# A change to a kernel

A Trainium2 kernel in raw Bass for eight cores. Each change is traced through the code before it is run; then its result is given, and at the end why.

## The inputs

The reference program's inputs, by name, type and shape, before any split over the cores:

~~~text
L0_attn_x: float32 [4, 2048, 256]
L0_attn_in_proj_w: float32 [128, 256]
L0_attn_log_decay: float32 [64]
L0_attn_frequency: float32 [64]
L0_attn_coupling: float32 [4, 16, 16]
L0_attn_out_proj_w: float32 [256, 128]
L0_attn_gate_w: float32 [256, 256]
L0_attn_gate_b: float32 [256]
L0_attn_n1_g: float32 [256]
L0_attn_n1_b: float32 [256]
L0_attn_n2_g: float32 [256]
L0_attn_n2_b: float32 [256]
L0_attn_mlp_w1: float32 [1024, 256]
L0_attn_mlp_b1: float32 [1024]
L0_attn_mlp_w2: float32 [256, 1024]
L0_attn_mlp_b2: float32 [256]
L0_ffn_ln_gamma: float32 [256]
L0_ffn_ln_beta: float32 [256]
L0_ffn_fc1_q: int32 [256, 1024]
L0_ffn_fc1_scales: float32 [2, 1024]
L0_ffn_fc1_bias: float32 [1024]
L0_ffn_fc2_q: int32 [1024, 256]
L0_ffn_fc2_scales: float32 [8, 256]
L0_ffn_fc2_bias: float32 [256]
~~~

## The kernel

This version passes the check below. Parts that the changes do not touch are left out, as marked.

~~~python
from contextlib import ExitStack
import concourse.bass as bass
from concourse import mybir
F32 = mybir.dt.float32
F32R = mybir.dt.float32r
BF16 = mybir.dt.bfloat16
I32 = mybir.dt.int32
ALU = mybir.AluOpType
ACT = mybir.ActivationFunctionType
P = 128
CORES = 8
EPS = 1e-5
# ... lines 13 to 16 left out
COLUMNS = (("n1_g", 2), ("n1_b", 2), ("n2_g", 2), ("n2_b", 2), ("gamma", 2), ("beta", 2), ("log_decay", 1),
           ("frequency", 1), ("b1", 8), ("fb1", 8), ("has_past", 1))
LATER_ROWS = ("mlp_b2", "fc2_b")
def build(nc, D, K2, M, TOKENS):
    K = K2 // 2
    KT, MT = D // P, M // P
    W = 256
    ST = W // P
    NG = TOKENS // W
    PT = TOKENS // P
    C = W
    CT = C // P
    NCH = TOKENS // C
    HALF = PT // 2
    TAB = C + NCH
    RING = 3
    SLOTS = MT // 2
    NCOL = sum(n for _, n in COLUMNS)
# ... lines 35 to 39 left out
    cols_d = din("cols", [P, NCOL])
    gain_rows_d = din("gain_rows", [P, D])
    later_rows_d = din("later_rows", [len(LATER_ROWS), D])
    gate_row_d = din("gate_row", [1, D])
    const_d = din("const", [P, 4, P])
    win_d = din("win", [P, KT, K2])
    win_rows_d = din("win_rows", [P, 2, D])
    wgate_d = din("wgate", [P, KT, D])
    wout_d = din("wout", [P, D])
    coup_d = din("coup", [P, P])
    w1_d = din("w1", [P, KT, M])
    w2_d = din("w2", [P, MT, D])
# ... lines 52 to 55 left out
    out_d = nc.dram_tensor("out", [P, NG * ST, D], F32, kind="ExternalOutput").ap()
    with ExitStack() as ctx:
        def sb(name, shape, dt=F32):
# ... lines 59 to 65 stand in the diff
        fdown_hi, fdown_lo = (sb(f"fdown_{h}", [P, MT, D], F32R) for h in ("hi", "lo"))
        win_raw, wgate_raw = sb("win_raw", [P, KT, K2])[:, :, :], sb("wgate_raw", [P, KT, D])[:, :, :]
        wup_raw, wdown_raw = sb("wup_raw", [P, KT, M])[:, :, :], sb("wdown_raw", [P, MT, D])[:, :, :]
        fup_raw, fdown_raw = wup_raw, wdown_raw
        wout_raw = sb("wout_raw", [P, D])
        coup = sb("coup_sb", [P, P])
        scales = sb("scales", [P, KT * M])
        const = sb("const_sb", [P, 4, P])
        ident, to_real, to_imag, swap = (const[:, k, :] for k in range(4))
        cols_sb = sb("cols_sb", [P, NCOL])
        gain_rows = sb("gain_rows_sb", [P, D])
        bias_sums = sb("bias_sums", [P, 2, 2])
        later_rows = sb("later_rows_sb", [P, len(LATER_ROWS), D])
        gate_row = sb("gate_row_sb", [1, D])
        gate_rest = sb("gate_rest", [1, 2, D])
        gate_parts = sb("gate_parts", [1, 3, D], BF16)
        gate_three = sb("gate_three", [3, D], BF16)
# ... lines 83 to 92 left out
        cos_t, sin_t = sb("cos_t", [P, TAB]), sb("sin_t", [P, TAB])
        spiral_tab = sb("spiral_tab", [P, NCH * C])
        spiral = [spiral_tab[:, c * C:(c + 1) * C] for c in range(NCH)]
# ... lines 96 to 105 left out
        past = sb("past", [P, PT, D])
        win_rows = sb("win_rows_sb", [P, 2, D])
        x_in = sb("x_in", [P, NG, ST, D])
        rows_g = sb("rows_g", [P, NG, ST, D])
        x2n = sb("x2n", [P, 2, ST, D])
        xT = sb("xT", [P, 2, KT, W])
        x1T_hi, x1T_lo = (sb(f"x1T_{h}", [P, 2, KT, W], F32R) for h in ("hi", "lo"))
        yT_hi, yT_lo = (sb(f"yT_{h}", [P, 2, KT, W], F32R) for h in ("hi", "lo"))
        turned_in = sb("turned_in", [P, NG, W])
        swing = sb("swing", [P, W])
        back = sb("back", [P, 2, 2, W])
        scanned = sb("scanned", [P, 2, W])
        gate = sb("gate", [P, NG, ST, D])
        past_flat = past[:, :, :].rearrange("p t d -> p (t d)")
        hid = past_flat[:, 0:2 * RING * W].rearrange("p (b m n) -> p b m n", b=RING, n=W)
        plain_T = past_flat[:, 2 * RING * W:(2 * RING + KT) * W].rearrange("p (k n) -> p k n", n=W)
# ... lines 122 to 126 left out
        hid_hi, hid_lo = (sb(f"hid_{h}", [P, RING, 2, W], F32R) for h in ("hi", "lo"))
        HALVES = ((slice(0, K), slice(K, K2)), (slice(K, K2), slice(0, K)))
# ... lines 129 to 141 left out
                    sb(f"{name}_{k}", [P, tiles]) for k in ("part", "ratio", "shift", "sums", "squares"))
                self.minus_mean = self.mv[:, :, 0]
        st_x, st_1, st_2, st_y, st_z = ([Stat(f"s{k}{g}", ST) for g in range(NG)] for k in "x12yz")
        st_p = [Stat(f"sp{h}", HALF) for h in range(2)]
        idle_rows = sb("idle_rows", [P, W], mybir.dt.bfloat16)
        minus_half = sb("minus_half", [P, HALF])
# ... lines 148 to 151 left out
        ps_T = ps("ps_T", [P, KT, W])
        ps_gate = ps("ps_gate", [P, ST, D])
        ps_beta_bank = ps("ps_beta", [P, 2, W])
        ps_out = ps("ps_out", [P, ST, D])
# ... lines 156 to 168 left out
        ps_coupled = ps_acc[:, 1, 0, :]
# ... lines 170 to 172 left out
        cols_in, gain_rows_in, later_rows_in, gate_row_in, const_in, win_in, wgate_in = (
            sem(n) for n in ("cols_in", "gain_rows_in", "later_rows_in", "gate_row_in", "const_in", "win_in", "wgate_in"))
        win_rows_in, wout_in, coup_in, w1_in, w2_in = (
            sem(n) for n in ("win_rows_in", "wout_in", "coup_in", "w1_in", "w2_in"))
        q1_in, q2_in, s1_in, s2_in, stored = (sem(n) for n in ("q1_in", "q2_in", "s1_in", "s2_in", "stored"))
        pool_made, weighted, half_made = (sem(n) for n in ("pool_made", "weighted", "half_made"))
        freq_split, angles_made, tables_arg, powers_made, cos_made, sin_made, half_sine = (
            sem(n) for n in ("freq_split", "angles_made", "tables_arg", "powers_made", "cos_made", "sin_made",
                             "half_sine"))
        tanh_made, offset_made, rows_centred = sem("tanh_made"), sem("offset_made"), sem("rows_centred")
# ... lines 183 to 188 stand in the diff
        wup_hid, wup_lod, wdown_hid, wdown_lod = (sem(n) for n in ("wup_hid", "wup_lod", "wdown_hid", "wdown_lod"))
        dequantised, ffn_hid, ffn_lod = sem("dequantised"), sem("ffn_hid"), sem("ffn_lod")
        offsets_read = sem("offsets_read")
# ... lines 192 to 194 left out
        dve_step, idle_made = sem("dve_step"), sem("idle_made")
        var_made, factor_made, inner_made = sem("var_made"), sem("factor_made"), sem("inner_made")
        xn_done, beta_ps, rot_in, turned, gate_ps, gate_done, out_ps, gated = (
            sem(n) for n in ("xn_done", "beta_ps", "rot_in", "turned", "gate_ps", "gate_done", "out_ps", "gated"))
        x1_shift = sem("x1_shift")
        x_shift, y_shift, x2n_done, x1b_done, yn_done, y_moved, zb_done = (
            sem(n) for n in ("x_shift", "y_shift", "x2n_done", "x1b_done", "yn_done", "y_moved", "zb_done"))
        T_ps, T_hid, T_lod = sem("T_ps"), sem("T_hid"), sem("T_lod")
# ... lines 203 to 206 left out
        last_acc, last_var, last_factor, last_out = (
            [sem(f"{n}{t}") for t in range(ST)] for n in ("last_acc", "last_var", "last_factor", "last_out"))
        PHASES = [("mlp", 0), ("mlp", 1), ("mlp", 2), ("ffn", 0), ("mlp", 3), ("ffn", 1), ("ffn", 2), ("ffn", 3)]
        Q = SLOTS * len(PHASES)
# ... lines 211 to 266 stand in the diff
        TURN = order_of(TENSOR, ("turn_x", "turn_x1", "turn_y"))
        plain = sorted(n for (turn, _), n in TURN.items() if turn != "turn_x")
        def low_before(n):
            return sum(k < n for k in plain)
        LOW = {step: low_before(n) + 1 for step, n in TURN.items() if n in plain}
# ... lines 272 to 277 left out
        def _(sp):
            def load_x(g):
                sp.dma_start(x_in[:, g, :, :], x_d[g]).then_inc(x_loaded[g], 16)
# ... lines 281 to 307 stand in the diff
            sp.wait_ge(turn_made, NCH - 1)
            sp.wait_ge(spiral_made, 1)
            sp.dma_start(scales[:, :].rearrange("p (k m) -> p k m", m=M), s1_d.partition_broadcast(P)).then_inc(
# ... lines 311 to 323 left out
        def _(pool):
# ... lines 325 to 335 left out
            def factor(variance, st):
                pool.wait_ge(var_made, VARIANCE[variance])
                nc.gpsimd.tensor_tensor(st.r, st.var[:, 0, :], minus_half[:, 0:st.r.shape[1]],
                                        ALU.pow).then_inc(factor_made, 1)
            def x_factor(g):
                factor(("x_variance", g), st_x[g])
            def past_factor(h):
# ... lines 343 to 348 stand in the diff
                factor(("half_result", g), st_y[g])
            def z_factor(g):
                factor(("result", g), st_z[g])
# ... lines 352 to 354 left out
            def x_inner(g):
# ... lines 356 to 405 left out
            def finish(g):
                pool.wait_ge(z_scaled, g + 1)
                nc.gpsimd.tensor_tensor(rows_g[:, g, :, :], rows_g[:, g, :, :], x_in[:, g, :, :],
                                        ALU.add).then_inc(out_done, 1)
            def last_z_factor(t):
                st = st_z[NG - 1]
# ... lines 412 to 418 stand in the diff
                        low_wdown=low_wdown, low_ffn=low_ffn, halve_offset=halve_offset, mlp_offset=mlp_offset,
                        low_hidden=low_hidden, finish=finish, split_gate_row=split_gate_row, weight_rows=weight_rows)
# ... lines 421 to 423 left out
        def _(pe):
            def three(dst, w_hi, w_lo, a_hi, a_lo, start, stop, **kw):
                nc.tensor.matmul(dst, w_hi, a_hi, start=start, stop=False, **kw)
# ... lines 427 to 433 stand in the diff
                for _ in range(IDLE.get((name, n), 0)):
                    nc.tensor.matmul(dst, idle_rows[:, 0:P], idle_rows[:, :], start=True, stop=True)
            def warm_in_gate(n):
# ... lines 437 to 440 left out
            def turn_rows(name, g, src, ready, count):
# ... lines 442 to 446 left out
                for k in range(KT):
                    for t in range(ST):
                        last = nc.tensor.transpose(ps_T[:, k, t * P:(t + 1) * P], src[:, t, k * P:(k + 1) * P],
                                                   ident)
                last.then_inc(T_ps, 1)
# ... lines 452 to 458 stand in the diff
            def beta(g):
# ... lines 460 to 469 left out
            def gate_product(g):
# ... lines 471 to 481 left out
                for t in range(ST):
                    last = nc.tensor.matmul(ps_gate[:, t, :], ones_three[:, :], gate_three[:, :], start=False, stop=True,
                                            skip_group_check=True)
                last.then_inc(gate_ps, 1)
            def out(g):
# ... lines 487 to 489 left out
                else:
# ... lines 491 to 499 stand in the diff
                pe.wait_ge(win_in, 16)
                for k in range(KT):
                    pair = cols_sb[:, first_col["n1_g"] + k:first_col["n1_b"] + k + 1:KT]
# ... lines 503 to 547 left out
            def up(q):
# ... lines 549 to 552 left out
                else:
                    w_hi, w_lo, a_hi, a_lo, turn = fup_hi, fup_lo, yT_hi, yT_lo, "turn_y"
                if q >= 2:
                    pe.wait_ge(slot_read, q - 1)
                if s == 0:
                    keep_busy("up", q, hidden(q, 0))
                    if kind == "ffn":
# ... lines 560 to 566 stand in the diff
                    pe.wait_ge(T_lod, len(LOW))
# ... lines 568 to 573 stand in the diff
                    if q == Q - 1:
                        last.then_inc(last_up, 1)
# ... lines 576 to 601 left out
            todo = dict(warm_in_gate=warm_in_gate, warm_in_slot=warm_in_slot,
                        turn_x=turn_x, turn_x1=turn_x1, turn_y=turn_y, beta=beta, gate_product=gate_product, out=out,
# ... lines 604 to 609 stand in the diff
            pe.wait_ge(low_done, Q - 1)
            for q, t in ((Q - 3, 0), (Q - 3, 1), (Q - 2, 0), (Q - 1, 0), (Q - 2, 1), (Q - 1, 1)):
# ... lines 612 to 618 left out
        def _(act):
            def scaled(dst, src, scale=1.0, bias=0.0):
                return nc.scalar.activation(dst, src, ACT.Identity, scale=scale, bias=bias)
# ... lines 622 to 639 left out
            def norm_x(g):
                act.wait_ge(x_shift, g)
                norm(rows_g[:, g, :, :], x_in[:, g, :, :], st_x[g], xn_done)
# ... lines 643 to 650 stand in the diff
            def move_last(_):
                act.wait_ge(yn_done, NG)
                for t in range(ST):
                    last = scaled(x_in[:, NG - 1, t, :], x_in[:, NG - 1, t, :], 1.0, st_2[NG - 1].shift[:, t:t + 1])
                last.then_inc(y_moved, 1)
            def move_x(g):
# ... lines 657 to 663 left out
            def plain_rows(turn, g, gain, offset):
                n = TURN[turn, g]
                act.wait_ge(T_ps, n)
                if LOW[turn, g] > 1:
                    act.wait_ge(T_lod, LOW[turn, g] - 1)
                for k in range(KT):
                    last = scaled(plain_T[:, k, :], ps_T[:, k, :], col(gain, k), col(offset, k))
# ... lines 671 to 676 stand in the diff
                if g == 0:
                    act.wait_ge(past_ps, NCH)
                plain_rows("turn_x1", g, "n2_g", "n2_b")
            def high_x1(g):
# ... lines 681 to 720 left out
            def high_wup(k):
                act.wait_ge(w1_in, 16)
                scaled(wup_hi[:, k, :], wup_raw[:, k, :]).then_inc(wup_hid, 1)
            def high_wdown(k):
                act.wait_ge(w2_in, 16)
# ... lines 726 to 731 stand in the diff
                if k < KT:
                    dst, src = fup_hi[:, k, :], fup_raw[:, k, :]
# ... lines 734 to 736 left out
            def gate_tanh(g):
                act.wait_ge(gate_ps, g + 1)
                nc.scalar.activation(gate[:, g, :, :], ps_gate[:, :, :], ACT.Tanh, scale=0.5).then_inc(gate_done, 1)
            def activate(q):
# ... lines 741 to 756 left out
                if q < Q - 1:
                    last.then_inc(slot_read, 1)
                    act.wait_ge(slot_read, q + 1)
                    scaled(high.rearrange("p m n -> p (m n)"),
                           plain.rearrange("p m n -> p (m n)")).then_inc(act_done, 1)
            def scale_z(g):
# ... lines 763 to 769 stand in the diff
            for name, n in SCALAR:
                todo[name](n)
            act.wait_ge(last_out[1], 1)
            act.dma_start(out_d[:, (NG - 1) * ST + 1, :], rows_g[:, NG - 1, 1, :]).then_inc(stored, 16)
        @block.vector
        def _(dve):
# ... lines 776 to 778 left out
            def link(ins):
                steps[0] += 1
                ins.then_inc(dve_step, 1)
                dve.wait_ge(dve_step, steps[0])
# ... lines 783 to 905 left out
            def norm_first(_):
# ... lines 907 to 910 left out
                last.then_inc(first_normed, 1)
            def x_mean(g):
# ... lines 913 to 918 stand in the diff
            def rotate_in(g):
                if g == 0:
# ... lines 921 to 929 left out
            def scan(g):
                b = g % 2
                if g == 0:
                    start = state0
# ... lines 934 to 939 stand in the diff
                    link(last)
                    link(nc.vector.scalar_tensor_tensor(out=carry, in0=end, scalar=cos_t[:, C:C + 1],
                                                        in1=carry_part, op0=ALU.mult, op1=ALU.subtract))
                    start = carry
                nc.vector.tensor_tensor_scan(scanned[:, b, :], a_val.to_broadcast([P, W]), turned_in[:, g, :], start,
                                             ALU.mult, ALU.add).then_inc(scanned_made, 1)
            def turn_back(g):
                b = g % 2
                dve.wait_ge(scanned_made, g + 1)
# ... lines 949 to 960 stand in the diff
                inner_ratio("x_inner", g, st_x[g])
            def first_residual(g):
                dve.wait_ge(gate_done, g + 1)
# ... lines 964 to 966 left out
                for t in range(ST):
                    last = nc.vector.scalar_tensor_tensor(
# ... lines 969 to 974 stand in the diff
            def x1_mean(g):
                dve.wait_ge(factor_made, FACTOR["x1_factor", g])
                take_off_mean(st_1[g]).then_inc(x1_shift, 1)
            def low_x1(g):
# ... lines 979 to 1064 left out
            def last_finish(t):
                st, z = st_z[NG - 1], rows_g[:, NG - 1, t, :]
# ... lines 1067 to 1069 left out
                nc.vector.scalar_tensor_tensor(out=z, in0=z, scalar=st.r[:, t:t + 1], in1=x_in[:, NG - 1, t, :],
                                               op0=ALU.mult, op1=ALU.add).then_inc(last_out[t], 1)
            todo = dict(split_frequency=split_frequency, low_last=low_last, low_hidden=low_hidden,
# ... lines 1073 to 1079 stand in the diff
                        second_residual=second_residual, half_result=half_result, y_mean=y_mean, low_y=low_y,
                        rest_of_z=rest_of_z, result=result, z_mean=z_mean, dequantise=dequantise)
            for name, n in VECTOR:
                todo[name](n)
def kernel(L0_attn_x, L0_attn_in_proj_w, L0_attn_log_decay, L0_attn_frequency, L0_attn_coupling, L0_attn_out_proj_w,
# ... lines 1085 to 1091 left out
    B, T, D = x.shape
    K2 = L0_attn_in_proj_w.shape[0]
    K = K2 // 2
    M = L0_attn_mlp_w1.shape[0]
    parts = CORES // B
# ... lines 1097 to 1107 left out
    win = np.asarray(L0_attn_in_proj_w)
    coupling = np.asarray(L0_attn_coupling)
    H, KH, _ = coupling.shape
    coup = np.zeros((P, P), np.float32)
    for h in range(2 * H):
        coup[h * KH:(h + 1) * KH, h * KH:(h + 1) * KH] = coupling[h % H]
    const = np.zeros((P, 4, P), np.float32)
    for p in range(P):
        const[p, 0, p] = 1
# ... lines 1117 to 1127 left out
        "win": tiles(win.T),
        "win_rows": np.ascontiguousarray(np.stack([win, np.concatenate([win[K:], win[:K]])], axis=1)),
        "wgate": tiles(np.asarray(L0_attn_gate_w).T),
        "wout": np.ascontiguousarray(np.asarray(L0_attn_out_proj_w).T),
        "coup": coup,
        "w1": tiles(np.asarray(L0_attn_mlp_w1).T),
        "w2": tiles(np.asarray(L0_attn_mlp_w2).T),
# ... lines 1135 to 1141 left out
        b, part = core // parts, core % parts
        mine = x[b, part * n:(part + 1) * n]
        past = x[b, 0:n][::-1] if part else np.zeros((n, D), x.dtype)
        has_past = np.full((P, 1), part, np.float32)
        cols = [has_past if name == "has_past" else columns(vectors[name]) for name, _ in COLUMNS]
        in_maps.append(dict(shared, x_own=blocks(mine, n // 256), x_past=blocks(past, 2),
                            cols=np.ascontiguousarray(np.concatenate(cols, axis=1))))
# ... lines 1149 to 1153 left out
        b, part = core // parts, core % parts
        out[b, part * n:(part + 1) * n] = r.results[core]["out"].transpose(1, 0, 2).reshape(n, D)
    return out
~~~

## The check

Each version is built for the chip and then run in the instruction-level simulator with its race detector on. The run must end, and the outputs must be finite and agree with the reference within bounds. A version can fail by a data race, a semaphore race, a deadlock, NaN or inf, wrong values, a read of memory that it has not written, or a refusal by the build. The simulator fills memory that was never written with NaN and refuses most reads of bytes that still belong to an earlier tile.

## Change 1, to the kernel above

~~~diff
--- before.py
+++ after.py
@@ -59,7 +59,7 @@
             return ctx.enter_context(nc.sbuf_tensor(name, shape, dt))
         def sem(name):
             return ctx.enter_context(nc.semaphore(name))
-        wout = sb("wout_sb", [P, D])
+        wout, wout_back = sb("wout_sb", [P, D]), sb("wout_back", [P, D])
         wup_hi, wup_lo = (sb(f"wup_{h}", [P, KT, M], F32R) for h in ("hi", "lo"))
         wdown_hi, wdown_lo = (sb(f"wdown_{h}", [P, MT, D], F32R) for h in ("hi", "lo"))
         fup_hi, fup_lo = (sb(f"fup_{h}", [P, KT, M], F32R) for h in ("hi", "lo"))
@@ -183,6 +183,8 @@
         plain_made, gate_row_split, slot_read = sem("plain_made"), sem("gate_row_split"), sem("slot_read")
         gate_three_in, past_summed, past_squared = sem("gate_three_in"), sem("past_summed"), sem("past_squared")
         gate_rest_made, first_normed = sem("gate_rest_made"), sem("first_normed")
+        first_var, first_factored, first_shifted, first_made, first_hid, first_lod = (
+            sem(n) for n in ("first_var", "first_factored", "first_shifted", "first_made", "first_hid", "first_lod"))
         scanned_made, back_made = sem("scanned_made"), sem("back_made")
         beta_bias_ps, coupled_ps, wout_made = (sem(n) for n in ("beta_bias_ps", "coupled_ps", "wout_made"))
         T_read = sem("T_read")
@@ -211,56 +213,58 @@
         phase_of = {what: p for p, what in enumerate(PHASES)}
         def in_order(text):
             return [(name, int(n)) for name, n in (step.split(":") for step in text.split())]
+        LOADS = in_order("""
+            cols:0 const:0 x:0 gate_row:0 past:0 gain_rows:0 x:1 past:1 wgate:0 x:2 win:0 gate_rows:0
+            later_rows:0 win_rows:0 x:3 w1:0 coup:0 wout:0 w2:0""")
         TENSOR = in_order("""
-            warm_in_gate:42 turn_x:0 gate_product:0 beta_bias:0 turn_spiral:0 turn_spiral:1 turn_spiral:2
-            past_sum:0 turn_spiral:3 beta:0 past_sum:1 spiral_total:0 past_sum:2 past_sum:3 couple:0 turn_x:1
-            state_of_offset:0 state:0 beta:1 out:0 gate_product:1 turn_x1:0 out:1 turn_x:2 up:0 turn_x:3 beta:2
-            up:1 up:2 beta:3 up:3 gate_product:2 turn_x1:1 down:0 out:2 down:1 down:2 gate_product:3 up:4 up:5
-            up:6 down:3 turn_x1:2 out:3 down:4 up:7 down:5 up:8 up:9 down:6 up:10 turn_y:0 down:7 down:8 up:11
-            up:12 down:9 up:13 up:14 down:10 turn_x1:3 down:11 up:15 down:12 down:13 up:16 down:14 up:17
-            turn_y:1 down:15 up:18 down:16 up:19 turn_y:2 down:17 up:20 down:18 down:19 up:21 up:22 up:23
-            down:20 down:21 up:24 up:25 down:22 down:23 turn_y:3 up:26 up:27 down:24 down:25 up:28 down:26 up:29
-            down:27 up:30 down:28 up:31""")
+            turn_x:0 gate_product:0 turn_spiral:0 turn_spiral:1 beta_bias:0 past_sum:0 turn_spiral:2
+            turn_spiral:3 beta:0 past_sum:1 past_sum:2 spiral_total:0 turn_x:1 past_sum:3 beta:1
+            state_of_offset:0 turn_x:2 couple:0 state:0 gate_product:1 out:0 beta:2 gate_product:2 turn_x1:0
+            out:1 turn_x:3 up:0 up:1 up:2 up:3 down:0 out:2 turn_x1:1 beta:3 gate_product:3 down:1 down:2 up:4
+            down:3 turn_x1:2 up:5 up:6 up:7 down:4 out:3 up:8 down:5 down:6 up:9 down:7 up:10 turn_y:0 down:8
+            down:9 up:11 up:12 up:13 down:10 turn_x1:3 up:14 down:11 turn_y:1 up:15 down:12 up:16 down:13
+            down:14 up:17 down:15 down:16 up:18 up:19 down:17 up:20 down:18 up:21 turn_y:2 down:19 up:22 down:20
+            up:23 down:21 down:22 up:24 up:25 down:23 up:26 down:24 turn_y:3 down:25 up:27 down:26 up:28 up:29
+            down:27 up:30 up:31 down:28""")
         SCALAR = in_order("""
-            decay_tanh:0 half_angle_sine:0 square_sine:0 sine:0 past_sums:0 move_x:0 past_squares:0
-            scale_spiral:0 scale_spiral:1 scale_spiral:2 centre_rows:0 scale_spiral:3 high_wup:0 norm_x:1
-            gate_tanh:0 move_x:1 copy_wout:0 norm_x:2 high_wdown:0 high_wup:1 high_wdown:1 norm_x1:0 gate_tanh:1
-            plain_x1:0 high_x1:0 move_x:2 norm_x:3 activate:0 move_x:3 activate:1 activate:2 norm_x1:1
-            plain_x1:1 activate:3 high_x1:1 gate_tanh:2 high_ffn:0 activate:4 activate:5 norm_x1:2 high_ffn:1
-            plain_x1:2 gate_tanh:3 high_x1:2 activate:6 activate:7 activate:8 norm_y:0 high_ffn:2 activate:9
-            plain_y:0 high_y:0 activate:10 activate:11 activate:12 high_ffn:3 norm_x1:3 activate:13 plain_x1:3
-            high_x1:3 activate:14 activate:15 norm_y:1 activate:16 plain_y:1 high_y:1 activate:17 norm_y:2
-            activate:18 activate:19 activate:20 plain_y:2 activate:21 activate:22 high_y:2 activate:23
-            activate:24 norm_y:3 activate:25 plain_y:3 activate:26 move_last:0 high_y:3 activate:27 scale_z:0
-            scale_z:1 activate:28 activate:29 activate:30 activate:31 scale_z:2""")
+            decay_tanh:0 sine:0 half_angle_sine:0 square_sine:0 past_sums:0 past_squares:0 move_x:0
+            scale_spiral:0 norm_x:1 scale_spiral:1 centre_rows:0 scale_spiral:2 high_wup:0 scale_spiral:3
+            high_wup:1 move_x:1 norm_x:2 gate_tanh:0 copy_wout:0 gate_tanh:1 norm_x:3 move_x:2 high_wdown:0
+            first_norm:0 high_wdown:1 first_norm:1 plain_x1:0 high_x1:0 gate_tanh:2 activate:0 activate:1
+            activate:2 move_x:3 norm_x1:1 plain_x1:1 activate:3 high_ffn:0 high_x1:1 norm_x1:2 activate:4
+            plain_x1:2 activate:5 high_x1:2 gate_tanh:3 activate:6 high_ffn:1 activate:7 activate:8 activate:9
+            norm_y:0 high_ffn:2 plain_y:0 activate:10 high_y:0 activate:11 high_ffn:3 norm_x1:3 activate:12
+            plain_x1:3 norm_y:1 activate:13 high_x1:3 activate:14 activate:15 activate:16 plain_y:1 activate:17
+            high_y:1 activate:18 activate:19 norm_y:2 activate:20 activate:21 plain_y:2 activate:22 high_y:2
+            activate:23 activate:24 activate:25 scale_z:0 norm_y:3 activate:26 plain_y:3 high_y:3 activate:27
+            activate:28 activate:29 activate:30 move_last:0 activate:31 scale_z:1 scale_z:2""")
         VECTOR = in_order("""
-            split_frequency:0 angles:0 angles:1 powers:0 x_variance:0 norm_first:0 cosine:0 spiral:0
-            turn_by_chunk:0 turn_by_chunk:1 past_stats:0 past_stats:1 past_variance:0 x_variance:1
-            past_variance:1 offsets:0 x_variance:2 x_ratio:0 x_mean:1 x_variance:3 rotate_in:0 x_ratio:3
-            offset_share:0 past_dots:0 x_ratio:1 scan:0 turn_back:0 x_mean:2 join_turned:0 rotate_in:1 scan:1
-            first_residual:0 turn_back:1 x1_variance:0 x1_mean:0 x_mean:3 x_ratio:2 join_turned:1 low_x1:0
-            first_residual:1 x1_variance:1 rotate_in:2 scan:2 x1_mean:1 rotate_in:3 turn_back:2 dequantise:0
-            join_turned:2 scan:3 dequantise:1 low_x1:1 turn_back:3 first_residual:2 x1_variance:2 join_turned:3
-            dequantise:2 x1_mean:2 second_residual:0 low_x1:2 half_result:0 y_mean:0 first_residual:3
-            x1_variance:3 low_y:0 second_residual:1 dequantise:3 x1_mean:3 half_result:1 low_x1:3
-            second_residual:2 rest_of_z:0 y_mean:1 half_result:2 y_mean:2 result:0 low_y:1 second_residual:3
-            half_result:3 low_y:2 rest_of_z:1 y_mean:3 result:1 z_mean:0 low_y:3 rest_of_z:2 z_mean:1 result:2
-            low_hidden:30 z_mean:2 rest_of_z:3 low_last:0 last_result:0 last_result:1 last_centre:0
-            last_centre:1 last_finish:0 last_finish:1""")
+            split_frequency:0 angles:0 angles:1 x_variance:0 powers:0 cosine:0 norm_first:0 x_variance:1
+            spiral:0 past_variance:0 past_stats:0 turn_by_chunk:0 x_mean:1 turn_by_chunk:1 x_ratio:0
+            past_stats:1 x_variance:2 offsets:0 past_variance:1 x_variance:3 rotate_in:0 offset_share:0 x_mean:2
+            x_ratio:2 past_dots:0 x_mean:3 rotate_in:1 scan:0 turn_back:0 scan:1 x_ratio:1 turn_back:1
+            first_tile:0 first_tile:1 first_shift:0 rotate_in:2 first_shift:1 join_turned:1 dequantise:0
+            dequantise:1 low_x1:0 first_residual:1 scan:2 x1_variance:1 turn_back:2 x1_mean:1 join_turned:2
+            first_residual:2 x1_variance:2 rotate_in:3 low_x1:1 x1_mean:2 scan:3 turn_back:3 second_residual:0
+            join_turned:3 low_x1:2 x_ratio:3 half_result:0 first_residual:3 y_mean:0 dequantise:2 dequantise:3
+            second_residual:1 x1_variance:3 low_y:0 x1_mean:3 half_result:1 y_mean:1 low_x1:3 rest_of_z:0
+            second_residual:2 half_result:2 result:0 low_y:1 z_mean:0 y_mean:2 low_y:2 second_residual:3
+            rest_of_z:1 half_result:3 y_mean:3 rest_of_z:2 result:1 rest_of_z:3 low_y:3 result:2 low_hidden:30
+            z_mean:1 z_mean:2 low_last:0 last_result:0 last_result:1 last_centre:0 last_centre:1 last_finish:0
+            last_finish:1""")
         POOL = in_order("""
-            split_gate_row:0 x_factor:0 weight_rows:0 past_factor:0 x_inner:0 x_factor:1 past_factor:1
-            x_factor:2 x_inner:1 x_inner:2 x_factor:3 x_inner:3 low_wup:0 halve_offset:0 low_wup:1 x1_factor:0
-            low_wup:2 mlp_offset:0 low_wdown:0 low_wup:3 low_wdown:1 low_wdown:2 low_hidden:0 x1_factor:1
-            low_wdown:3 low_hidden:1 low_hidden:2 low_hidden:3 mlp_offset:1 x1_factor:2 low_hidden:4
-            low_hidden:5 low_ffn:0 x2_factor:0 low_hidden:6 low_hidden:7 mlp_offset:2 y_factor:0 low_hidden:8
-            low_ffn:1 low_ffn:2 low_hidden:9 low_hidden:10 low_hidden:11 x1_factor:3 low_hidden:12 x2_factor:1
-            low_ffn:3 low_hidden:13 y_inner:0 y_factor:1 low_hidden:14 low_hidden:15 x2_factor:2 mlp_offset:3
-            low_hidden:16 y_factor:2 low_hidden:17 low_hidden:18 low_hidden:19 y_inner:1 y_inner:2 low_hidden:20
-            x2_factor:3 low_hidden:21 low_hidden:22 low_hidden:23 y_factor:3 y_inner:3 z_factor:0 low_hidden:24
-            low_hidden:25 z_factor:1 low_hidden:26 low_hidden:27 finish:0 finish:1 low_hidden:28 low_hidden:29
-            z_factor:2 finish:2 last_z_factor:0 last_z_factor:1""")
-        IDLE = {("out", 0): 14, ("turn_x1", 0): 9, ("turn_x", 0): 29, ("gate_product", 0): 10, ("out", 1): 2,
-                ("beta", 1): 9, ("gate_product", 1): 34, ("turn_x", 2): 4}
+            split_gate_row:0 x_factor:0 x_factor:1 x_inner:0 past_factor:0 weight_rows:0 x_inner:1
+            halve_offset:0 x_factor:2 past_factor:1 x_factor:3 x_inner:2 low_wup:0 low_wup:1 low_wup:2 low_wup:3
+            low_wdown:0 first_factor:0 low_wdown:1 first_factor:1 low_hidden:0 x1_factor:1 x_inner:3
+            low_hidden:1 mlp_offset:0 low_wdown:2 low_wdown:3 low_hidden:2 x1_factor:2 low_hidden:3 low_hidden:4
+            low_ffn:0 x2_factor:0 low_hidden:5 mlp_offset:1 low_hidden:6 mlp_offset:2 low_hidden:7 y_factor:0
+            y_inner:0 low_hidden:8 low_hidden:9 low_ffn:1 x2_factor:1 x1_factor:3 low_hidden:10 low_ffn:2
+            y_factor:1 low_hidden:11 low_hidden:12 low_ffn:3 low_hidden:13 low_hidden:14 low_hidden:15
+            x2_factor:2 low_hidden:16 y_factor:2 low_hidden:17 z_factor:0 low_hidden:18 low_hidden:19
+            mlp_offset:3 low_hidden:20 low_hidden:21 y_inner:1 y_inner:2 low_hidden:22 low_hidden:23 x2_factor:3
+            low_hidden:24 y_factor:3 low_hidden:25 y_inner:3 low_hidden:26 z_factor:1 low_hidden:27 finish:0
+            low_hidden:28 low_hidden:29 z_factor:2 finish:1 finish:2 last_z_factor:0 last_z_factor:1""")
+        IDLE = {("turn_x1", 0): 28, ("turn_x", 0): 27, ("gate_product", 0): 6, ("turn_x", 2): 3}
         def order_of(steps, names):
             found = [step for step in steps if step[0] in names]
             return {step: n for n, step in enumerate(found, 1)}
@@ -281,27 +285,26 @@
             def load_past(h):
                 part = slice(h * HALF, (h + 1) * HALF)
                 sp.dma_start(past[:, part, :], past_d[h]).then_inc(past_loaded[h], 16)
-            sp.dma_start(cols_sb[:, :], cols_d).then_inc(cols_in, 16)
-            sp.dma_start(gate_row[:, :], gate_row_d).then_inc(gate_row_in, 16)
-            sp.dma_start(const[:, :, :], const_d).then_inc(const_in, 16)
-            load_x(0)
-            load_past(0)
-            load_past(1)
-            sp.dma_start(win_raw, win_d).then_inc(win_in, 16)
-            sp.dma_start(wgate_raw, wgate_d).then_inc(wgate_in, 16)
-            sp.dma_start(win_rows[:, :, :], win_rows_d).then_inc(win_rows_in, 16)
-            sp.dma_start(gain_rows[:, :], gain_rows_d).then_inc(gain_rows_in, 16)
-            sp.wait_ge(gate_row_split, 4)
-            for part in range(3):
-                sp.dma_start(gate_three[part:part + 1, :], gate_parts[:, part, :]).then_inc(gate_three_in, 16)
-            load_x(1)
-            sp.dma_start(wout_raw[:, :], wout_d).then_inc(wout_in, 16)
-            sp.dma_start(coup[:, :], coup_d).then_inc(coup_in, 16)
-            load_x(2)
-            sp.dma_start(wup_raw, w1_d).then_inc(w1_in, 16)
-            load_x(3)
-            sp.dma_start(wdown_raw, w2_d).then_inc(w2_in, 16)
-            sp.dma_start(later_rows[:, :, :], later_rows_d.partition_broadcast(P)).then_inc(later_rows_in, 16)
+            def load(tile, tensor, landed):
+                sp.dma_start(tile, tensor).then_inc(landed, 16)
+            def gate_rows(_):
+                sp.wait_ge(gate_row_split, 4)
+                for part in range(3):
+                    load(gate_three[part:part + 1, :], gate_parts[:, part, :], gate_three_in)
+            todo = dict(cols=lambda _: load(cols_sb[:, :], cols_d, cols_in),
+                        gate_row=lambda _: load(gate_row[:, :], gate_row_d, gate_row_in),
+                        const=lambda _: load(const[:, :, :], const_d, const_in), x=load_x, past=load_past,
+                        win=lambda _: load(win_raw, win_d, win_in),
+                        wgate=lambda _: load(wgate_raw, wgate_d, wgate_in),
+                        win_rows=lambda _: load(win_rows[:, :, :], win_rows_d, win_rows_in),
+                        gain_rows=lambda _: load(gain_rows[:, :], gain_rows_d, gain_rows_in), gate_rows=gate_rows,
+                        wout=lambda _: load(wout_raw[:, :], wout_d, wout_in),
+                        coup=lambda _: load(coup[:, :], coup_d, coup_in),
+                        w1=lambda _: load(wup_raw, w1_d, w1_in), w2=lambda _: load(wdown_raw, w2_d, w2_in),
+                        later_rows=lambda _: load(later_rows[:, :, :], later_rows_d.partition_broadcast(P),
+                                                  later_rows_in))
+            for name, n in LOADS:
+                todo[name](n)
             sp.wait_ge(wup_lod, 4)
             sp.dma_start(fup_raw.bitcast(I32), q1_d).then_inc(q1_in, 16)
             sp.wait_ge(spiral_ps, NCH)
@@ -343,6 +346,11 @@
                 factor(("past_variance", h), st_p[h])
             def x1_factor(g):
                 factor(("x1_variance", g), st_1[g])
+            def first_factor(t):
+                st = st_1[0]
+                pool.wait_ge(first_var, t + 1)
+                nc.gpsimd.tensor_tensor(st.r[:, t:t + 1], st.var[:, 0, t:t + 1], minus_half[:, 0:1],
+                                        ALU.pow).then_inc(first_factored, 1)
             def x2_factor(g):
                 factor(("second_residual", g), st_2[g])
             def y_factor(g):
@@ -412,7 +420,7 @@
                 pool.wait_ge(last_var[t], 1)
                 nc.gpsimd.tensor_tensor(st.r[:, t:t + 1], st.var[:, 0, t:t + 1], minus_half[:, 0:1],
                                         ALU.pow).then_inc(last_factor[t], 1)
-            todo = dict(last_z_factor=last_z_factor,
+            todo = dict(first_factor=first_factor, last_z_factor=last_z_factor,
                         x_factor=x_factor, past_factor=past_factor, x1_factor=x1_factor,
                         x2_factor=x2_factor, y_factor=y_factor, z_factor=z_factor, x_inner=x_inner,
                         y_inner=y_inner, low_wup=low_wup,
@@ -427,7 +435,6 @@
                 nc.tensor.matmul(dst, w_hi, a_lo, start=False, stop=False, **kw)
                 return nc.tensor.matmul(dst, w_lo, a_hi, start=False, stop=stop, **kw)
             def idle_products(dst, n):
-                pe.wait_ge(idle_made, 1)
                 for _ in range(n):
                     nc.tensor.matmul(dst, idle_rows[:, 0:P], idle_rows[:, :], start=True, stop=True)
             def keep_busy(name, n, dst):
@@ -452,7 +459,21 @@
             def turn_x(g):
                 pe.wait_ge(const_in, 16)
                 turn_rows("turn_x", g, rows_g[:, g, :, :], xn_done if g else first_normed, max(g, 1))
+            def first_turn(_):
+                n = TURN["turn_x1", 0]
+                if n >= 2:
+                    pe.wait_ge(T_read, n - 1)
+                keep_busy("turn_x1", 0, ps_T[:, 0, :])
+                for t in range(ST):
+                    pe.wait_ge(x2n_done if t == ST - 1 else first_made, 1)
+                    for k in range(KT):
+                        last = nc.tensor.transpose(ps_T[:, k, t * P:(t + 1) * P], x2n[:, 0, t, k * P:(k + 1) * P],
+                                                   ident)
+                last.then_inc(T_ps, 1)
             def turn_x1(g):
+                if g == 0:
+                    first_turn(g)
+                    return
                 turn_rows("turn_x1", g, x2n[:, g % 2, :, :], x2n_done, g + 1)
             def turn_y(g):
                 turn_rows("turn_y", g, rows_g[:, g, :, :], yn_done, g + 1)
@@ -491,9 +512,12 @@
                     pe.wait_ge(gated, g)
                 keep_busy("out", g, ps_out[:, 0, :])
                 pe.wait_ge(turned, g + 1)
+                parts = [(0, wout), (1, wout_back)][:2 if g == 0 else 1]
                 for t in range(ST):
-                    last = nc.tensor.matmul(ps_out[:, t, :], back[:, b, 0, t * P:(t + 1) * P], wout[:, :],
-                                            start=(t == 0), stop=True, skip_group_check=True)
+                    for k, weight in parts:
+                        last = nc.tensor.matmul(ps_out[:, t, :], back[:, b, k, t * P:(t + 1) * P], weight[:, :],
+                                                start=(t == 0 and k == 0), stop=(k == len(parts) - 1),
+                                                skip_group_check=True)
                 last.then_inc(out_ps, 1)
             def beta_bias_product(_):
                 pe.wait_ge(cols_in, 16)
@@ -560,7 +584,9 @@
                         pe.wait_ge(ffn_lod, KT)
                 if q in (0, 2):
                     pe.wait_ge(wup_lod, KT * (q // 2 + 1))
-                if s == 0:
+                if q == 0:
+                    pe.wait_ge(first_lod, 1)
+                elif s == 0:
                     pe.wait_ge(T_lod, LOW[turn, g])
                 if q == Q - 1:
                     pe.wait_ge(T_read, len(TURN))
@@ -568,6 +594,8 @@
                 for h in range(2):
                     m = 2 * s + h
                     for c in range(KT):
+                        if q == 0 and h == 0 and c == KT - 1:
+                            pe.wait_ge(T_lod, LOW[turn, g])
                         last = three(hidden(q, h), w_hi[:, c, m * P:(m + 1) * P],
                                      w_lo[:, c, m * P:(m + 1) * P], a_hi[:, b, c, :], a_lo[:, b, c, :],
                                      start=(c == 0), stop=(c == KT - 1))
@@ -604,6 +632,7 @@
                         beta_bias=beta_bias_product, turn_spiral=turn_spiral,
                         past_sum=past_sum, spiral_total=spiral_total, state_of_offset=state_of_offset, state=state,
                         couple=couple, up=up, down=down)
+            pe.wait_ge(idle_made, 1)
             for name, n in TENSOR:
                 todo[name](n)
             pe.wait_ge(act_done, Q - 1)
@@ -643,8 +672,13 @@
             def norm_y(g):
                 act.wait_ge(y_shift, g + 1)
                 norm(rows_g[:, g, :, :], x_in[:, g, :, :], st_y[g], yn_done)
+            def first_norm(t):
+                st = st_1[0]
+                act.wait_ge(first_shifted, t + 1)
+                scaled(x2n[:, 0, t, :], rows_g[:, 0, t, :], st.r[:, t:t + 1],
+                       st.shift[:, t:t + 1]).then_inc(x2n_done if t == ST - 1 else first_made, 1)
             def norm_x1(g):
-                act.wait_ge(x1_shift, g + 1)
+                act.wait_ge(x1_shift, g)
                 if g >= 2:
                     act.wait_ge(T_ps, TURN["turn_x1", g - 2])
                 norm(x2n[:, g % 2, :, :], rows_g[:, g, :, :], st_1[g], x2n_done)
@@ -671,6 +705,10 @@
                 last.then_inc(T_read, 1)
             def high_rows(turn, g, hi):
                 act.wait_ge(T_read, TURN[turn, g])
+                if (turn, g) == ("turn_x1", 0):
+                    for k in range(KT):
+                        scaled(hi[:, 0, k, :], plain_T[:, k, :]).then_inc(T_hid if k == KT - 1 else first_hid, 1)
+                    return
                 scaled(hi[:, g % 2, :, :].rearrange("p k n -> p (k n)"),
                        plain_T[:, :, :].rearrange("p k n -> p (k n)")).then_inc(T_hid, 1)
             def plain_x1(g):
@@ -726,6 +764,8 @@
                 scaled(wdown_hi[:, half(k), :], wdown_raw[:, half(k), :]).then_inc(wdown_hid, 1)
             def copy_wout(_):
                 act.wait_ge(coupled_ps, 1)
+                for to, of in HALVES:
+                    scaled(wout_back[of, :], ps_coupled[to, :], -0.5)
                 scaled(wout[:, :], ps_coupled, 0.5).then_inc(wout_made, 1)
             def high_ffn(k):
                 act.wait_ge(dequantised, k + 1)
@@ -763,7 +803,7 @@
                 act.wait_ge(z_ready, g + 1)
                 norm(rows_g[:, g, :, :], rows_g[:, g, :, :], st_z[g], z_scaled)
             todo = dict(decay_tanh=decay_tanh, half_angle_sine=half_angle_sine, square_sine=square_sine, sine=sine,
-                        norm_x=norm_x, norm_y=norm_y, norm_x1=norm_x1, move_last=move_last, move_x=move_x,
+                        first_norm=first_norm, norm_x=norm_x, norm_y=norm_y, norm_x1=norm_x1, move_last=move_last, move_x=move_x,
                         plain_x1=plain_x1, plain_y=plain_y, high_x1=high_x1, high_y=high_y, past_sums=past_sums, past_squares=past_squares, scale_spiral=scale_spiral, centre_rows=centre_rows,
                         high_wup=high_wup, high_wdown=high_wdown, copy_wout=copy_wout, high_ffn=high_ffn,
                         gate_tanh=gate_tanh, activate=activate, scale_z=scale_z)
@@ -913,6 +953,15 @@
                 dve.wait_ge(factor_made, FACTOR["x_factor", g])
                 take_off_mean(st_x[g]).then_inc(x_shift, 1)
             def low_T(turn, g, hi, lo):
+                if (turn, g) == ("turn_x1", 0):
+                    for k in range(KT):
+                        if k == KT - 1:
+                            dve.wait_ge(T_hid, LOW[turn, g])
+                        else:
+                            dve.wait_ge(first_hid, 1)
+                        nc.vector.tensor_tensor(lo[:, 0, k, :], plain_T[:, k, :], hi[:, 0, k, :].bitcast(F32),
+                                                ALU.subtract).then_inc(T_lod if k == KT - 1 else first_lod, 1)
+                    return
                 dve.wait_ge(T_hid, LOW[turn, g])
                 nc.vector.tensor_tensor(lo[:, g % 2, :, :], plain_T, hi[:, g % 2, :, :].bitcast(F32),
                                         ALU.subtract).then_inc(T_lod, 1)
@@ -934,6 +983,7 @@
                     dve.wait_ge(state_ps, 1)
                     link(nc.vector.tensor_tensor(state0, ps_state, col("has_past"), ALU.mult))
                 else:
+                    dve.wait_ge(scanned_made, g)
                     end = scanned[:, 1 - b, W - 1:W]
                     for to, of in HALVES:
                         last = nc.vector.tensor_tensor(carry_part[to, :], end[of, :], sin_t[of, C:C + 1], ALU.mult)
@@ -949,12 +999,15 @@
                 if g >= 2:
                     dve.wait_ge(out_ps, g - 1)
                 nc.vector.tensor_tensor(back[:, b, 0, :], scanned[:, b, :], cos_t[:, 0:W], ALU.mult)
+                if g == 0:
+                    nc.vector.tensor_tensor(back[:, b, 1, :], scanned[:, b, :], sin_t[:, 0:W], ALU.mult).then_inc(turned, 1)
+                    return
                 for to, of in HALVES:
                     last = nc.vector.tensor_tensor(back[to, b, 1, :], scanned[of, b, :], sin_t[of, 0:W], ALU.mult)
                 last.then_inc(back_made, 1)
             def join_turned(g):
                 b = g % 2
-                dve.wait_ge(back_made, g + 1)
+                dve.wait_ge(back_made, g)
                 nc.vector.tensor_tensor(back[:, b, 0, :], back[:, b, 0, :], back[:, b, 1, :],
                                         ALU.subtract).then_inc(turned, 1)
             def x_ratio(g):
@@ -969,6 +1022,29 @@
                         out=rows_g[:, g, t, :], in0=rows_g[:, g, t, :], scalar=st_x[g].ratio[:, t:t + 1],
                         in1=ps_out[:, t, :], op0=ALU.mult, op1=ALU.add)
                 last.then_inc(gated, 1)
+            def first_tile(t):
+                st, to = st_1[0], slice(t, t + 1)
+                if t == 0:
+                    dve.wait_ge(gate_done, 1)
+                    dve.wait_ge(out_ps, 1)
+                link(nc.vector.scalar_tensor_tensor(out=ps_out[:, t, :], in0=gate[:, 0, t, :], scalar=1.0,
+                                                    in1=ps_out[:, t, :], op0=ALU.add, op1=ALU.mult))
+                last = nc.vector.scalar_tensor_tensor(
+                    out=rows_g[:, 0, t, :], in0=rows_g[:, 0, t, :], scalar=st_x[0].ratio[:, to],
+                    in1=ps_out[:, t, :], op0=ALU.mult, op1=ALU.add)
+                if t == ST - 1:
+                    last.then_inc(gated, 1)
+                    dve.wait_ge(gated, 1)
+                else:
+                    link(last)
+                link(nc.vector.bn_stats(st.raw[:, t, :], rows_g[:, 0, t, :]))
+                link(nc.vector.bn_aggr(st.mv[:, t, :], st.raw[:, t, :]))
+                nc.vector.tensor_scalar(st.var[:, 0, to], st.mv[:, t, 1:2], EPS, None, ALU.add).then_inc(first_var, 1)
+            def first_shift(t):
+                st, to = st_1[0], slice(t, t + 1)
+                dve.wait_ge(first_factored, t + 1)
+                nc.vector.tensor_scalar(st.shift[:, to], st.mv[:, t, 0:1], st.r[:, to], -1.0, ALU.mult,
+                                        ALU.mult).then_inc(first_shifted, 1)
             def x1_variance(g):
                 dve.wait_ge(gated, g + 1)
                 variances(st_1[g], rows_g[:, g, :, :], EPS)
@@ -1073,7 +1149,7 @@
                         last_result=last_result, last_centre=last_centre,
                         last_finish=last_finish, angles=angles, powers=powers, cosine=cosine,
                         spiral=spiral_and_sum, turn_by_chunk=turn_by_chunk, past_variance=past_variance,
-                        past_stats=past_stats, norm_first=norm_first, offsets=offsets, offset_share=offset_share, past_dots=past_dots,
+                        first_tile=first_tile, first_shift=first_shift, past_stats=past_stats, norm_first=norm_first, offsets=offsets, offset_share=offset_share, past_dots=past_dots,
                         x_variance=x_variance, x_mean=x_mean,
                         rotate_in=rotate_in, scan=scan, turn_back=turn_back, join_turned=join_turned,
                         x_ratio=x_ratio, first_residual=first_residual, x1_variance=x1_variance, x1_mean=x1_mean, low_x1=low_x1,
~~~

### Trace

1. Hunks in order.
- `wout_back` [P, D] is added in SBUF.
- Six semaphores `first_var` to `first_lod` are added.
- `LOADS` is new, the four engine orders change, and `IDLE` shrinks.
- The SP loads become a table.
- Pool gains `first_factor`.
- PE: the `idle_made` wait moves to the head of the queue, `first_turn` is added, `out(0)` becomes two products per tile, and `up(0)` waits on `first_lod` and then `T_lod`.
- ACT: `first_norm`, `norm_x1` waits `x1_shift >= g`, `high_rows` is split by k, and `copy_wout` fills `wout_back`.
- DVE: `low_T` is split, `scan` waits on `scanned_made`, `turn_back(0)` increments `turned`, `join_turned` waits on g, and `first_tile` and `first_shift` are added.

2. Does `out(0)` compute the old value? The old form was back0 − back1, with back1[to] = scanned[of]·sin[of], times `wout`. Now back1[p] = scanned[p]·sin[p] on all rows, and `wout_back[of] = -0.5 * ps_coupled[to]`, which is −wout[to]. The sum over p = of gives −scanned[of]·sin[of]·wout[to] for both halves. The values are equal.

3. Accumulation in `ps_out` (2·256·4 = 2048 bytes, one bank, taking D = 256). At t=0,k=0 `start=True` clears the bank's bits and writes columns 0..255. At k=1 the bits are set, so it adds. At t=1,k=0 there is no start and the bits are clear, so it overwrites; k=1 adds. The Trainium skill (PSUM) states this rule for one `first_mm` with disjoint columns. It holds.

4. Who makes `wout_back` before PE reads it? Two `scaled` writes precede `scaled(wout...)...then_inc(wout_made, 1)` on ACT. The skill calls the ScalarE queue strict FIFO, and the semaphore-bearing instruction is the last of the three. The PE wait on `wout_made` is in the omitted start of `out`. Operands start at partitions 0 and 64, and the input is PSUM, which ScalarE may read.

5. Counts of `turned` and `back_made`. `turn_back(0)` gives `turned` 1 and no `back_made`. `turn_back(1..3)` gives `back_made` 1..3, and `join_turned(1..3)` waits for 1..3 and gives `turned` 2..4. `out(g)` waits g+1. `turn_back(2)` reuses `back[:,0]` after `out_ps >= 1`, which follows both products of `out(0)`. `join_turned:0` is absent from VECTOR. It closes.

6. `scan:1` now reads `end` with few operations between. The new `dve.wait_ge(scanned_made, g)` gives >= 1 for scan 1, >= 2 for scan 2 and >= 3 for scan 3. This also orders the reuse of `carry`. `rotate_in:1` precedes scan 0 on the same queue, so its output is covered by the same wait. It closes.

7. `first_tile`. For t=0: `gate_done` 1, `out_ps` 1, a linked PSUM update, then rows_g, linked. For t=1: the rows_g write increments `gated` to 1 and waits for it. `bn_stats`, `bn_aggr` and the variance follow with links. `first_residual(1)` raises `gated` to 2, as `x1_variance(1)` expects. Each instruction has at most one PSUM tensor input. `out(1)` waits `gated >= 1`, past every `ps_out` read by both tiles. There is no collision.

8. The statistics chain: `first_var` 1, 2; `first_factor` waits t+1; `first_shift` waits `first_factored` t+1 and computes mean·r·(−1); `first_norm` waits `first_shifted` t+1. ACT's read of `st.r` is ordered through DVE. `first_factor` uses its own semaphore, so `factor_made` counts only listed factors. The maps behind `VARIANCE` and `FACTOR` are left out, and no printed line looks up (x1, 0).

9. `x2n_done`: `first_norm:1` gives 1 and `norm_x1:1` gives 2. `x1_shift`: `x1_mean:1` gives 1, and `norm_x1(1)` waits 1. `first_turn` waits `first_made` 1 for tile 0 and `x2n_done` 1 for tile 1. `norm_x1(2)` waits `T_ps` >= TURN[turn_x1,0]. It closes.

10. TURN by the new TENSOR: x0=1, x1=2, x2=3, x1_0=4, x3=5, x1_1=6, x1_2=7, y0=8, x1_3=9, y1=10, y2=11, y3=12. The ACT moves run move_x 0,1,2, plain_x1:0, move_x:3, plain_x1:1, plain_x1:2, plain_y:0, plain_x1:3, plain_y 1,2,3: the same order. The high and low steps both run x1 0,1,2, y0, x1_3, y1,y2,y3, so LOW 1..8 matches.

11. Split turn with KT=2: high k=0 gives `first_hid`, and k=1 gives `T_hid` 1. Low k=0 waits `first_hid` and gives `first_lod`; k=1 waits `T_hid` 1 and gives `T_lod` 1. `up(0)` h=0,c=0 reads only k=0 after `first_lod`. Before c=1 it waits `T_lod` 1, and h=1 comes later. `plain_x1:1` waits `T_lod` 1 before overwriting `plain_T`. It closes.

12. Is there an early cycle? Scan 0 needs `state:0`. Before it on PE are turn_x:1, beta:1, turn_x:2 and couple. These need norm_x 1 and 2 and move_x 0 and 1. DVE has issued x_mean 1 and 2 and rotate_in:0 before scan 0, and pool has x_factor 0..3 first. On SP, `gate_rows` waits for `split_gate_row`, pool's first step, and `gate_row` is loaded earlier. No cycle is seen.

13. Middle of the orders. turn_x:3 needs `T_read` 4 from plain_x1:0, and first_norm and turn_x1:0 precede. `out:2` needs join_turned:2 and `gated` 2; DVE reaches both before low_x1:1, which needs turn_x1:1 after `out:2`. `x1_factor:1` stands behind low_hidden:0, which needs up:0 and low_x1:0, placed before first_residual:1. Pool's x1_factor:2 precedes low_hidden:3, and down:3 precedes turn_x1:2. Consistent.

14. Late part. result:0 precedes low_y:1 on DVE. It needs down:15, which PE issues before up:20, the first reader of low_y:1. z_mean:0 precedes y_mean:2, and z_factor:0 needs only low_hidden:17 before it. y_mean:3 needs pool's y_factor:3 after low_hidden:24, and up:24 needs low_y:2, already issued. result:1 needs down:23. No cycle.

15. Does `move_last`, now after activate:30, block DVE? `rest_of_z:3` now precedes `low_y:3`, and up:28..31 need low_y:3. A wait on `y_moved` inside `rest_of_z(3)` would close a cycle. The waiter of `y_moved` is left out. The printed reader of the shifted `x_in` is `last_finish`, issued last on DVE, which makes no cycle. The body of `rest_of_z` is also left out, so this stays an open risk.

16. The `idle_made` wait before the TENSOR loop covers `keep_busy("turn_x", 0, ...)`, since `warm_in_gate` is gone from TENSOR. In `first_turn` idle products write `ps_T` after the `T_read` 3 wait. Growth is 1 KiB per partition and six semaphores; neither total can be formed.

17. Table steps are also reordered: `sine:0` before `half_angle_sine:0`, `past_variance:0` before `past_stats:0`, and `couple:0` next to `state:0`. Their bodies and the bank of `ps_state` are left out, so they neither prove nor exclude a fault.

18. Weighing. Every printed new handoff closes. The riskiest new access is `up(0)` reading half-made x1T data, closed by `pe.wait_ge(T_lod, LOW[turn, g])` at c = KT−1. The chief doubts are the unseen waiter of `y_moved` (a hang) and unseen neighbours of reordered steps. The forecast is a pass.

Verdict before the run: it passes the check (chance of passing: 69 in 100).

### Result

The version passed the check. It also gave the right result on a Trainium2 chip.

## Why change 1 passed

A near version deadlocked:

~~~text
DeadlockException: Deadlock detected!
simulate(): machine quiescent with 16 timeline(s) still parked — deadlock:
  Core 0: ACT waits for DVE, DVE waits for ACT.
  Core 0: ACT is stuck at I-1662 (Activation, kernel.py:651): x1_shift (Sem185) is 1 and must be >= 2. DVE I-2266 (TensorScalarPtr, kernel.py:854) would add 1, but comes 19 instructions after I-2238, where DVE is stuck; 1 more instruction would add to it.
  Core 0: DVE is stuck at I-2238 (TensorTensor, kernel.py:967): T_hid (Sem194) is 1 and must be >= 2. ACT I-1676 (Activation, kernel.py:651) would add 1, but comes 9 instructions after I-1662, where ACT is stuck; 6 more instructions would add to it.
[cut]
~~~

From that version to this one (the hunks that bear on the fault; 4 others are left out):

~~~diff
--- before.py
+++ after.py
@@ -680,5 +679,5 @@
                        st.shift[:, t:t + 1]).then_inc(x2n_done if t == ST - 1 else first_made, 1)
             def norm_x1(g):
-                act.wait_ge(x1_shift, g + 1)
+                act.wait_ge(x1_shift, g)
                 if g >= 2:
                     act.wait_ge(T_ps, TURN["turn_x1", g - 2])
~~~

The riskiest place is the renumbered count on `x1_shift`. Tile group 0 now goes through `first_shift` and `first_norm`, which use `first_shifted`, and `x1_mean:0` is gone from VECTOR. So `x1_mean:1`, `x1_mean:2` and `x1_mean:3` raise `x1_shift` to 1, 2 and 3. `act.wait_ge(x1_shift, g)` asks for exactly those values.

The near version kept `act.wait_ge(x1_shift, g + 1)`. Its ACT stops where `x1_shift` "is 1 and must be >= 2", which is `norm_x1(1)`. The next increment is `x1_mean:2`, likely I-2266. DVE stands before it at I-2238, where `T_hid` is 1 and must be 2; that is likely `low_x1:1`, which needs `high_x1:1` (likely I-1676), queued on ACT behind the blocked norm. The passing VECTOR also has `low_x1:1 x1_mean:2`, so its order would not have avoided this cycle; the lower wait does.

In the kernel before the change, `g + 1` was right because `x1_mean:0` supplied the first count. The deciding rule comes from the code: a wait needs its count from increments that do not stand behind something waiting on it. The message confirms it. Such a cycle would also hang a chip (not run).

The trace in hindsight. Step 9 decided it: "`x1_shift`: `x1_mean:1` gives 1, and `norm_x1(1)` waits 1." Steps 10, 11 and 13 closed the related `T_hid`, `T_lod` and turn counts.

Step 15 left `rest_of_z:3` against `move_last:0` open because the waiter of `y_moved` is left out; the pass shows that no such cycle exists. Steps 4, 8, 16 and 17 also leaned on left-out lines: the `wout_made` wait, the `VARIANCE` and `FACTOR` maps, the space total and the reordered table steps. The build and run settle them for the simulator, and the chip run gave the right result.

To carry over. When one iteration is taken off a shared semaphore and given its own, recount every remaining wait on the old one, and check that a wait one too high does not reach for an increment queued behind its own dependents.
